# Reordered start-up and first row block: norms, unit-row transposes, hi/lo splits and mask loads over all engines

A Trainium2 kernel in raw Bass, reviewed for correctness before it was run.

## The reference

~~~python
import numpy as np
import jax
import jax.numpy as jnp
def _softmax(x, axis=-1):
    return jax.nn.softmax(x, axis=axis)
def _gelu(x):
    return jax.nn.gelu(x, approximate=True)
def _silu(x):
    return jax.nn.silu(x)
def _sigmoid(x):
    return jax.nn.sigmoid(x)
def _layernorm(x, axis=-1, eps=1e-05):
    m = jnp.mean(x, axis=axis, keepdims=True)
    v = jnp.var(x, axis=axis, keepdims=True)
    return (x - m) / jnp.sqrt(v + eps)
def _scatter_add(tgt, idx, src, axis=0):
    return tgt.at[idx].add(src)
def _segment_sum(src, seg, n):
    return jax.ops.segment_sum(src, seg, n)
kernel_name = 'mk_adj_resnorm_d2_adj_r2_215f1f'
def setup_inputs(seed: int=0):
    np.random.seed(seed)
    _w = jnp.asarray
    def _rec_inputs():
        import jax
        import jax.numpy as jnp
        _gk = jax.random.key(seed)
        x = -0.000929 + 1 * jax.random.normal(jax.random.fold_in(_gk, 1), (4096, 128), jnp.float32)
        _w = (1.0 + jnp.arange(4096, dtype=jnp.float32)) ** (-0.5)
        _w = _w / _w.mean()
        _pij = jnp.clip(0.000488281 * _w[:, None] * _w[None, :], 0.0, 1.0)
        _a = jax.random.uniform(jax.random.fold_in(_gk, 2), (4096, 4096)) < _pij
        _a = jnp.logical_or(_a, jnp.eye(4096, dtype=bool))
        _af = _a.astype(jnp.float32)
        adj = _af
        return (x, adj)
    x, adj = _rec_inputs()
    def _L0_gnn_setup():
        import jax, jax.numpy as jnp
        import numpy as np
        N = 4096
        D = 128
        EDGE_P = 0.005
        key = jax.random.key(seed)
        kx, ka, kb = jax.random.split(key, 3)
        x = jax.random.normal(kx, (N, D), dtype=jnp.float32)
        adj = (jax.random.uniform(ka, (N, N)) < EDGE_P).astype(jnp.float32)
        adj = jnp.maximum(adj, jnp.eye(N, dtype=jnp.float32))
        beta = jax.random.uniform(kb, (1,), dtype=jnp.float32)
        return {'x': x, 'adj': adj, 'beta': beta}
    _L0_gnn_all = _L0_gnn_setup()
    _L0_gnn_in = {k: v for k, v in _L0_gnn_all.items() if k in ('beta',)}
    del _L0_gnn_all
    def _L1_gnn_setup():
        import jax, jax.numpy as jnp
        import numpy as np
        N = 5000
        IN_C = 128
        OUT_C = 128
        key = jax.random.key(seed)
        k1, k2, k3 = jax.random.split(key, 3)
        x = jax.random.normal(k1, (N, IN_C), dtype=jnp.float32)
        edge_index = jax.random.uniform(k2, (N, N), dtype=jnp.float32)
        limit = float(np.sqrt(6.0 / (IN_C + OUT_C)))
        weight = jax.random.uniform(k3, (IN_C, OUT_C), dtype=jnp.float32, minval=-limit, maxval=limit)
        return {'x': x, 'edge_index': edge_index, 'weight': weight}
    _L1_gnn_all = _L1_gnn_setup()
    _L1_gnn_in = {k: v for k, v in _L1_gnn_all.items() if k in ('weight',)}
    del _L1_gnn_all
    return {'x': x, 'adj': adj, 'L0_gnn_beta': _L0_gnn_in['beta'], 'L1_gnn_weight': _L1_gnn_in['weight']}
def reference(x, adj, L0_gnn_beta, L1_gnn_weight):
    import jax
    import jax.numpy as jnp
    def _L0_gnn_ref(x, adj, beta):
        import jax, jax.numpy as jnp
        import numpy as np
        N = 4096
        D = 128
        EDGE_P = 0.005
        norm2 = jnp.linalg.norm(x, axis=1, keepdims=True)
        cos = beta[0] * (x @ x.T) / (norm2 @ norm2.T + 1e-07)
        masked = cos + (1.0 - adj) * -1000000000.0
        P = jax.nn.softmax(masked, axis=1)
        return P @ x
    def _L1_gnn_ref(x, edge_index, weight):
        import jax, jax.numpy as jnp
        import numpy as np
        N = 5000
        IN_C = 128
        OUT_C = 128
        support = jnp.matmul(x, weight)
        output = jnp.matmul(edge_index, support)
        return output
    x = _layernorm(x + _L0_gnn_ref(x, adj, L0_gnn_beta), axis=-1)
    x = _layernorm(x + _L1_gnn_ref(x, adj, L1_gnn_weight), axis=-1)
    return x
_drawn_inputs = setup_inputs
def setup_inputs(seed=0):
    import zlib
    import numpy as np
    out = dict(_drawn_inputs(seed))
    spreads = {}
    factors = {}
    for name, (base, spread) in spreads.items():
        noise = np.random.default_rng([zlib.crc32(name.encode()), seed]).standard_normal(out[name].shape)
        drawn = base * np.exp(spread * noise) if base else spread * noise
        out[name] = jnp.asarray(drawn.astype(out[name].dtype))
    for name, factor in factors.items():
        out[name] = (out[name] * factor).astype(out[name].dtype)
    return out
~~~

## The kernel before

This version passed the check below.

Parts that the change does not touch are left out, as marked.

~~~python
from contextlib import ExitStack
import concourse.bass as bass
from concourse import mybir
F32 = mybir.dt.float32
F16 = mybir.dt.float16
U8 = mybir.dt.uint8
U16 = mybir.dt.uint16
F8 = mybir.dt.float8e4
I32 = mybir.dt.int32
ALU = mybir.AluOpType
ACT = mybir.ActivationFunctionType
AX = mybir.AxisListType
RMAX = bass.bass_isa.ReduceOp.max
P = 128
EPS_LN = 1e-5
EPS_COS = 1e-7
def resnorm_graph_kernel(nc, x, adj, beta, weight, x1_dram, x1p_dram, q_dram, adj8_dram, out):
    N, D = x.shape
    BI = 512
    NB = N // BI
    IT = BI // P
    NT = N // P
    NP = NT // 2
    NPAIR = NB * NP
    LAG = 3
    RING = 4
    XC = 2 * D + 1
    HB = BI // 2
    HT = IT // 2
    NC = 4
    CT = NT // NC
    MP = 4
    FIRST = [(0, 1), (1, 1), (2, 2)]
    EPRE = 2.0 ** 5
    ECAST = 2.0 ** 10
    LSC = 2.0 ** 11
    USC = 2.0 ** 15
    assert D == P and NP % RING == 0
    with ExitStack() as ctx:
        def sb(name, shape, dt):
            return ctx.enter_context(nc.sbuf_tensor(name, shape, dt))
        def sem(name):
            return ctx.enter_context(nc.semaphore(name))
# ... lines 44 to 46 left out
        E = sb("E", [P, RING, 2, BI], F32)
# ... lines 48 to 56 left out
        w_sb = sb("w_sb", [P, D], F32)
        ident = sb("ident", [P, P], F32)
        n2 = sb("n2", [P, NT], F32)
        rn = sb("rn", [P, NT], F32)
# ... lines 61 to 76 left out
        x1p_all = uT[:, :, :].rearrange("p a (t d) -> p (a t) d", d=2 * D)
        x1p_last = x1p_all[:, NT - IT:NT, :].rearrange("p t (a d) -> p t a d", d=D)
        e_flat = E[:, :, :, :].rearrange("p s a i -> p (s a i)")
        stage = e_flat[:, 0:6 * BI].rearrange("p (s t d) -> p s t d", s=2, d=3 * D)
# ... lines 81 to 88 left out
        psum = ctx.enter_context(nc.psum_tensor("psum", [P, 8, 512], F32))
        S = [psum[:, 2 * s:2 * s + 2, :] for s in range(2)]
        O = [psum[:, 4 + t, :] for t in range(IT)]
        BT = [psum[:, s, :] for s in range(2)]
        C = [psum[:, 2 + s, :] for s in range(2)]
        BT_half = [BT[1], O[0]]
        C_half = [C[1], O[1]]
        x_in = [sem(f"x_in{c}") for c in range(NC)]
        w_in = sem("w_in")
        beta_in = sem("beta_in")
        piece_cast = [sem(f"piece_cast{c}") for c in range(MP)]
        piece_in = [sem(f"piece_in{c}") for c in range(MP)]
        first_cast = [sem(f"first_cast{f}") for f in range(len(FIRST))]
        first_in = [sem(f"first_in{f}") for f in range(len(FIRST))]
        xres_in = sem("xres_in")
        consts = sem("consts")
        q_filled = sem("q_filled")
        q_moved = sem("q_moved")
        q_stored = sem("q_stored")
        q_row_in = sem("q_row_in")
# ... lines 109 to 115 left out
        rn_done = sem("rn_done")
        norms = sem("norms")
        ext_step = sem("ext_step")
        ext_turned = sem("ext_turned")
# ... lines 120 to 128 left out
        uT_hi = sem("uT_hi")
        uT_lo = sem("uT_lo")
        s_filled = sem("s_filled")
        e_done = sem("e_done")
# ... lines 133 to 138 left out
        o_read = sem("o_read")
        chain = sem("chain")
        stats_done = sem("stats_done")
        rstd_done = sem("rstd_done")
        shift_done = sem("shift_done")
        x1_done = sem("x1_done")
        x1_stored = sem("x1_stored")
        x1_hi = sem("x1_hi")
        x1_split = sem("x1_split")
        x1p_stored = sem("x1p_stored")
        x1p_in = [sem(f"x1p_in{g}") for g in range(4)]
# ... lines 150 to 168 left out
        PW = N // MP
# ... lines 170 to 179 left out
        def last_block(b):
            return isinstance(b, int) and b == NB - 1
        def later(b):
            return not isinstance(b, int) or b > 0
        def x1_parts(b):
            return x1p_last if last_block(b) else x1p
        UG = NT // 4
        def u_bank(g):
            return 4 + g % 4
        def chunk(c):
            return slice(c * CT, (c + 1) * CT)
        def uT_out(part, g):
            return uT[:, part, g * 512:(g + 1) * 512].rearrange("q (c p a) -> q c a p", c=2, a=2)
        def uT_in(g):
            return psum[:, u_bank(g), :].rearrange("q (c a p) -> q c a p", c=2, a=2)
        q_turned = psum[0:NT, 7, 0:P]
        ext_turn = psum[0:NT, 2, 0:P]
        rows_turn = psum[:, 3, 0:NT]
        @block.sync
        def _(sp):
            for c in range(NC):
                half = slice(c * CT // 2, (c + 1) * CT // 2)
                sp.dma_start(rows_in_twos(xfull)[:, half, :], x_c[:, half, :]).then_inc(x_in[c], 16)
            sp.dma_start(rows_in_twos(xres[:, :, :]), x_v[0]).then_inc(xres_in, 16)
            def load_mask(b):
                if b == NB - 2:
                    sp.wait_ge(uT_filled, UG)
                if b == NB - 1:
                    sp.wait_ge(x_lo, NC)
                for c in range(MP):
                    if b == 0 and c == 0:
                        for f, (k, n) in enumerate(FIRST):
                            sp.wait_ge(first_cast[f], 16)
                            sp.dma_start_transpose(adjT[:, 0, k:k + n, :],
                                                   first_piece(adj8_v, f).bitcast(U16)).then_inc(first_in[f], 16)
                        continue
                    sp.wait_ge(piece_cast[c], pieces_in(b, c))
                    if pieces_in(b, c) > 16:
                        sp.wait_ge(piece_in[c], pieces_in(b - 1, c))
                    sp.dma_start_transpose(adjT[:, b, c * NP // MP:(c + 1) * NP // MP, :],
                                           piece(adj8_v, b, c).bitcast(U16)).then_inc(piece_in[c], 16)
            load_mask(0)
            sp.wait_ge(q_moved, 1)
            sp.dma_start(q_v, q_T[:, :]).then_inc(q_stored, 16)
            sp.wait_ge(q_stored, 16)
            def load_q_row(b):
                if b > 0:
                    sp.wait_ge(masked, NP * b)
                    sp.wait_ge(q_row_in, 16 * b)
                sp.dma_start(q_row[:, :], q_dram[0:1, b * BI:(b + 1) * BI].to_broadcast([P, BI])).then_inc(q_row_in, 16)
            def store_x1(b):
                sp.wait_ge(x1_done, b + 1)
                sp.dma_start(x1_v[b], x1[:, :, :]).then_inc(x1_stored, 16)
            def store_x1p(b):
                sp.wait_ge(x1_split, b + 1)
                sp.dma_start(x1p_v[b], x1p[:, :, :, :].rearrange("p t a d -> p t (a d)")).then_inc(x1p_stored, 16)
            def load_xres(b):
                sp.dma_start(rows_in_twos(xres[:, :, :]), x_v[b]).then_inc(xres_in, 16)
            load_q_row(0)
            load_mask(1)
            for b in range(1, NB):
                load_q_row(b)
                if b + 1 < NB:
                    load_mask(b + 1)
                store_x1(b - 1)
                load_xres(b)
                if b < NB - 1:
                    store_x1p(b - 1)
            sp.wait_ge(s_filled, NPAIR)
            sp.wait_ge(x1p_stored, 16 * (NB - 2))
            for g in range(3):
                s = slice(g * NT // 4, (g + 1) * NT // 4)
                sp.dma_start(x1p_all[:, s, :], x1p_l[:, s, :]).then_inc(x1p_in[g], 16)
            store_x1p(NB - 2)
            sp.wait_ge(x1p_stored, 16 * (NB - 1))
# ... lines 255 to 278 left out
            sp.wait_ge(y_half_stored, 32)
        @block.gpsimd
        def _(pool):
            nc.gpsimd.memset(ident[:, :], 0.0).then_inc(consts, 1)
            nc.gpsimd.memset(xaug[:, :, D:D + 1], 1.0).then_inc(consts, 1)
            nc.gpsimd.memset(half_pow[:, :], -0.5).then_inc(consts, 1)
            nc.gpsimd.memset(ext[:, :], 0.0).then_inc(consts, 1)
            pool.wait_ge(consts, 4)
            nc.gpsimd.affine_select(out=ident[:, :], in_=ident[:, :], compare_op=ALU.not_equal, fill=1.0,
                                    base=0, pattern=[[-1, P]], channel_multiplier=1).then_inc(consts, 1)
            def cast(k):
                b, c = divmod(k, MP)
                if k == 2:
                    pool.wait_ge(first_in[k], 16)
                elif k > 2:
                    pool.wait_ge(piece_in[(k - 2) % MP], pieces_in(*divmod(k - 2, MP)))
                pool.dma_start(piece(adj8_v, b, c), piece(adj_v, b, c)).then_inc(piece_cast[c], 16)
            def cast_first(f):
                pool.dma_start(first_piece(adj8_v, f), first_piece(adj_v, f)).then_inc(first_cast[f], 16)
            def inverse_norms(c):
                pool.wait_ge(n2_done, c + 1)
                nc.gpsimd.tensor_tensor(rn[:, chunk(c)], n2[:, chunk(c)], half_pow[:, chunk(c)],
                                        ALU.pow).then_inc(rn_done, 1)
            pool.wait_ge(x_in[1], 16)
            cast_first(0)
            cast_first(1)
            inverse_norms(0)
            cast_first(2)
            cast(1)
            inverse_norms(1)
            inverse_norms(2)
            inverse_norms(3)
            for k in range(2, 2 * MP + 2):
                cast(k)
            def power(done, o, n):
                pool.wait_ge(stats_done, done)
                nc.gpsimd.tensor_tensor(rstd[:, o:o + n], rstd[:, o:o + n], half_pow[:, 0:n], ALU.pow).then_inc(rstd_done, 1)
            for b in range(NB - 1):
                power(b + 1, 0, IT)
                for k in range((b + 2) * MP + 2, (b + 3) * MP + 2):
                    if k < NB * MP:
                        cast(k)
                pool.wait_ge(x1_hi, b + 1)
                nc.gpsimd.tensor_tensor(x1p[:, :, 1, :], x1[:, :, :], x1p[:, :, 0, :],
                                        ALU.subtract).then_inc(x1_split, 1)
            power(NB, 0, IT)
            for r in range(NB - 1):
                power(NB + r + 1, IT * (r % 2), IT)
            for half in range(2):
                power(2 * NB + half, IT + half * HT, HT)
        @block.scalar
        def _(act):
            act.dma_start(col(C_B), beta.rearrange("(a b) -> a b", a=1).to_broadcast([P, 1])).then_inc(beta_in, 16)
            act.dma_start(w_sb[:, :], weight).then_inc(w_in, 16)
            for c in range(1, NC):
                act.wait_ge(x_in[c], 16)
                for t in range(c * CT + CT // 2, (c + 1) * CT):
                    last = nc.scalar.activation(work[:, t, :], xfull[:, t, :], ACT.Square, accum_out=n2[:, t:t + 1])
                last.then_inc(squares_a, 1)
            def uT_hi_part(g):
                act.wait_ge(uT_filled, g + 1)
                nc.scalar.activation(uT_out(0, g), uT_in(g), ACT.Copy).then_inc(uT_hi, 1)
            for g in range(UG // 2):
                uT_hi_part(g)
            act.wait_ge(beta_ready, 2)
            act.wait_ge(flag_set, 1)
            small = act.value_load(flag[0:1, 0:1], min_val=0, max_val=1)
            def exp_pair(b, m):
                n = b * NP + m
                act.wait_ge(s_filled, n + 1)
                act.wait_ge(scaled, (n + 1) * small + 1)
                if later(b) or m >= RING:
                    act.wait_ge(lo_done, n - RING + 1)
                nc.scalar.activation(E[:, m % RING, :, :], S[m % 2], ACT.Exp,
                                     bias=col(C_BB), scale=col(C_BS)).then_inc(e_done, 1)
            def split_hi(b, m):
                n = b * NP + m
                act.wait_ge(masked, n + 1)
                if later(b) or m >= RING:
                    act.wait_ge(pv_done, n - RING + 1)
                nc.scalar.activation(eh[:, m % RING, :, :], E[:, m % RING, :, :], ACT.Copy,
                                     scale=ECAST).then_inc(hi_done, 1)
            def xaug_hi(c):
                act.wait_ge(xs_step, 5)
                nc.scalar.activation(xaug[:, chunk(c), 0:D], xfull[:, chunk(c), :], ACT.Copy,
                                     scale=col(C_XS)).then_inc(x_hi, 1)
            def read_out(b):
                if later(b):
                    act.wait_ge(o_read, 2 * b)
                for half in range(2):
# ... lines 369 to 372 left out
                    nc.scalar.activation(o_lo[:, half * HT:(half + 1) * HT, :],
                                         psum[:, 4 + half * HT:4 + (half + 1) * HT, D:XC],
                                         ACT.Copy).then_inc(o_lo_read, 1)
            def normalise(b, ts):
                if 0 in ts:
                    act.wait_ge(shift_done, b + 1)
                    if later(b):
                        act.wait_ge(x1_stored, 16 * b)
                        act.wait_ge(x1_split, b)
                for t in ts:
                    last = nc.scalar.activation(x1[:, t, :], h[:, t, :], ACT.Identity, bias=shift[:, t:t + 1],
                                                scale=rstd[:, t:t + 1])
                if IT - 1 in ts:
                    last.then_inc(x1_done, 1)
            def split_x1_hi(b):
                act.wait_ge(x1_done, b + 1)
                if later(b) and not last_block(b):
                    act.wait_ge(x1p_stored, 16 * b)
                nc.scalar.activation(x1_parts(b)[:, :, 0, :], x1[:, :, :], ACT.Copy).then_inc(x1_hi, 1)
            for m in range(NP):
                exp_pair(0, m)
                if m % 2 == 0 and m < 2 * NC:
                    xaug_hi(m // 2)
                if m in (1, 2):
                    uT_hi_part(UG // 2 + 2 * m - 2)
                    uT_hi_part(UG // 2 + 2 * m - 1)
                if m > 0:
                    split_hi(0, m - 1)
            for b in range(1, NB):
                for m in range(NP):
                    if m == LAG:
                        read_out(b - 1)
                    exp_pair(b, m)
                    split_hi(b, m - 1)
                    if m in (11, 12, 13, 14):
                        normalise(b - 1, [m - 11])
                    if m == 15:
                        split_x1_hi(b - 1)
            split_hi(NB, -1)
            read_out(NB - 1)
            normalise(NB - 1, range(IT))
            act.wait_ge(s_filled, NPAIR)
            split_x1_hi(NB - 1)
            for r in range(NB - 1):
                act.wait_ge(agg_done, r + 1)
                if r > 1:
# ... lines 419 to 426 left out
        def _(dve):
            dve.wait_ge(beta_in, 16)
            nc.vector.tensor_scalar_mul(col(C_BS), col(C_B), 1.0 / (USC * USC)).then_inc(beta_ready, 1)
            nc.vector.tensor_scalar(col(C_BB), col(C_B), -1.0, col(C_B), ALU.mult, ALU.min).then_inc(beta_ready, 1)
            def sum_squares(c):
                dve.wait_ge(x_in[c], 16)
                for t in range(c * CT, c * CT + (CT if c == 0 else CT // 2)):
                    last = nc.vector.tensor_tensor_reduce(out=work[:, t, :], in0=xfull[:, t, :], in1=xfull[:, t, :],
# ... lines 435 to 437 left out
            def clamp(c):
# ... lines 439 to 441 left out
                nc.vector.tensor_scalar_max(n2[:, chunk(c)], n2[:, chunk(c)], 1e-36).then_inc(n2_done, 1)
            def unit_rows(c):
                dve.wait_ge(rn_done, c + 1)
                nc.vector.scalar_tensor_tensor(out=work[:, chunk(c), :], in0=xfull[:, chunk(c), :], scalar=USC,
                                               in1=rn[:, chunk(c)].unsqueeze(2).to_broadcast([P, CT, D]),
                                               op0=ALU.mult, op1=ALU.mult).then_inc(u_done, 1)
            def uT_lo_part(g):
                dve.wait_ge(uT_hi, g + 1)
                nc.vector.tensor_tensor(uT_out(1, g), uT_in(g), uT_out(0, g), ALU.subtract).then_inc(uT_lo, 1)
            def partition_extremes():
                dve.wait_ge(n2_done, NC)
                dve.wait_ge(consts, 5)
                nc.vector.tensor_scalar_mul(neg[:, :], n2[:, :], -1.0).then_inc(ext_step, 1)
                nc.vector.reduce_max(ext[:, 0:1], n2[:, :], AX.X).then_inc(ext_step, 1)
                dve.wait_ge(ext_step, 1)
                nc.vector.reduce_max(ext[:, 1:2], neg[:, :], AX.X).then_inc(ext_step, 1)
            def extremes():
                dve.wait_ge(ext_turned, 1)
                nc.vector.reduce_max(ext_all[:, :], ext_turn, AX.X).then_inc(ext_step, 1)
                dve.wait_ge(ext_step, 4)
                nc.vector.tensor_copy(ext_rows[:, :], ext_all[:, :].to_broadcast([NT, P])).then_inc(ext_spread, 1)
            def scales():
                dve.wait_ge(rows_turned, 1)
                nc.vector.tensor_copy(sc[:, C_G0:C_G1 + 1], rows_turn[:, 0:2]).then_inc(maxima, 1)
                dve.wait_ge(maxima, 1)
                nc.vector.tensor_scalar(flag[:, :], col(C_G1), -2.0, None, ALU.is_gt).then_inc(flag_set, 1)
                px = col(C_PX).bitcast(I32)
                nc.vector.tensor_scalar(px, col(C_G0).bitcast(I32), 0x7F800000, 1, ALU.bitwise_and,
# ... lines 470 to 472 left out
                dve.wait_ge(flag_set, 1)
                nc.vector.tensor_copy(col(C_T2), flag[:, :]).then_inc(scaled, 1)
                dve.wait_ge(xs_step, 2)
                nc.vector.tensor_scalar(px, px, 0x7F800000, None, ALU.bitwise_and).then_inc(xs_step, 1)
                dve.wait_ge(xs_step, 3)
                nc.vector.tensor_scalar_mul(col(C_XI), col(C_PX), 2.0 ** -14).then_inc(xs_step, 1)
                dve.wait_ge(xs_step, 4)
                nc.vector.reciprocal(col(C_XS), col(C_XI)).then_inc(xs_step, 1)
            sum_squares(0)
            clamp(0)
            sum_squares(1)
            clamp(1)
            sum_squares(2)
            unit_rows(0)
            clamp(2)
            sum_squares(3)
            clamp(3)
            partition_extremes()
            unit_rows(1)
            extremes()
            uT_lo_part(0)
            scales()
            uT_lo_part(1)
            unit_rows(2)
            uT_lo_part(2)
            small = dve.value_load(flag[0:1, 0:1], min_val=0, max_val=1)
            uT_lo_part(3)
            dve.wait_ge(rn_done, NC)
            nc.vector.reciprocal(q[:, :], rn[:, :]).then_inc(norms, 1)
            unit_rows(3)
            dve.wait_ge(q_filled, 1)
            nc.vector.tensor_copy(q_T[:, :], q_turned).then_inc(q_moved, 1)
            def add_small_term(b, m):
                n = b * NP + m
                dve.wait_ge(s_filled, n + 1)
                dve.wait_ge(q_row_in, 16 * (b + 1))
                if later(b) or m >= RING:
                    dve.wait_ge(lo_done, n - RING + 1)
                for a in range(2):
                    num, den = E[:, m % RING, a, 0:HB], E[:, m % RING, a, HB:BI]
                    for half in range(2):
# ... lines 514 to 532 left out
            def mask_pair(b, m):
                n = b * NP + m
                dve.wait_ge(e_done, n + 1)
                if not later(b) and m < 3:
                    dve.wait_ge(first_in[m], 16)
                elif m == 0:
                    dve.wait_ge(piece_in[0], 16 * b)
                elif m % (NP // MP) == 0:
                    dve.wait_ge(piece_in[m // (NP // MP)], 16 * (b + 1))
                e = E[:, m % RING, :, :]
                nc.vector.scalar_tensor_tensor(out=e, in0=e, scalar=EPRE, in1=mask_bytes(b, m), op0=ALU.mult,
                                               op1=ALU.min).then_inc(masked, 1)
            def split_lo(b, m):
                n = b * NP + m
                dve.wait_ge(hi_done, n + 1)
                s = m % RING
                nc.vector.scalar_tensor_tensor(out=el[:, s, :, :], in0=E[:, s, :, :], scalar=ECAST, in1=eh[:, s, :, :],
                                               op0=ALU.mult, op1=ALU.subtract).then_inc(lo_done, 1)
            def moments(src, o, ts, base):
                for t in ts:
                    last = nc.vector.bn_stats(stats[:, o + t, :], src(t))
                if IT - 1 in ts:
                    last.then_inc(chain, 1)
            def combine(o, base, n=IT, order=chain):
                dve.wait_ge(order, base + 1)
                s_ = slice(o, o + n)
                nc.vector.tensor_tensor(tmp[:, 0, s_], stats[:, s_, 1], stats[:, s_, 4], ALU.add)
                nc.vector.tensor_tensor(tmp[:, 1, s_], stats[:, s_, 1], stats[:, s_, 4], ALU.subtract)
                nc.vector.tensor_tensor(tmp[:, 2, s_], stats[:, s_, 2], stats[:, s_, 5], ALU.add).then_inc(order, 1)
            def scale_eps(scale):
                return EPS_LN * scale if scale < 1.0 else EPS_LN * LSC * LSC
            def mean_var(o, base, n=IT, order=chain, scale=1.0):
                s_ = slice(o, o + n)
                dve.wait_ge(order, base + 2)
# ... lines 567 to 569 left out
                nc.vector.tensor_scalar_mul(mean[:, s_], tmp[:, 0, s_], 0.5).then_inc(order, 1)
            def variance(o, base, n=IT, order=chain):
                s_ = slice(o, o + n)
                dve.wait_ge(order, base + 3)
                nc.vector.tensor_tensor(rstd[:, s_], tmp[:, 1, s_], tmp[:, 2, s_], ALU.add).then_inc(stats_done, 1)
            def read_out(b):
                if later(b):
                    dve.wait_ge(x1_done, b)
                for half in range(2):
                    t = slice(half * HT, (half + 1) * HT)
                    dve.wait_ge(o_lo_read, 2 * b + half + 1)
                    nc.vector.tensor_tensor(h[:, t, :], psum[:, 4 + half * HT:4 + (half + 1) * HT, 0:D],
                                            o_lo[:, t, 1:D + 1], ALU.add).then_inc(o_read, 1)
                nc.vector.reciprocal(rden[:, :], o_lo[:, :, 0]).then_inc(chain, 1)
            def scale_den(b):
                dve.wait_ge(chain, 6 * b + 1)
                nc.vector.tensor_scalar_mul(rden[:, :], rden[:, :], col(C_XI)).then_inc(chain, 1)
            def residual(b, ts):
                dve.wait_ge(o_read, 2 * (b + 1))
                dve.wait_ge(chain, 6 * b + 2)
                dve.wait_ge(xres_in, 16 * (b + 1))
                for t in ts:
                    last = nc.vector.scalar_tensor_tensor(out=h[:, t, :], in0=h[:, t, :], scalar=rden[:, t:t + 1],
                                                          in1=xres[:, t, :], op0=ALU.mult, op1=ALU.add)
                if IT - 1 in ts:
                    last.then_inc(chain, 1)
            def row_moments(b, ts):
                dve.wait_ge(chain, 6 * b + 3)
                moments(lambda t: h[:, t, :], 0, ts, 6 * b + 3)
            def row_shift(b):
                dve.wait_ge(rstd_done, b + 1)
                nc.vector.scalar_tensor_tensor(out=shift[:, :], in0=mean[:, 0:IT], scalar=-1.0, in1=rstd[:, 0:IT],
                                               op0=ALU.mult, op1=ALU.mult).then_inc(shift_done, 1)
            def norm_stats(b):
                combine(0, 6 * b + 3)
                mean_var(0, 6 * b + 3, scale=1.0 / (LSC * LSC))
                variance(0, 6 * b + 3)
            def xaug_lo(c):
                dve.wait_ge(x_hi, c + 1)
                nc.vector.scalar_tensor_tensor(out=xaug[:, chunk(c), D + 1:XC], in0=xfull[:, chunk(c), :],
                                               scalar=col(C_XS), in1=xaug[:, chunk(c), 0:D], op0=ALU.mult,
                                               op1=ALU.subtract).then_inc(x_lo, 1)
            def layer(tiny):
                for m in range(NP):
                    if tiny:
                        add_small_term(0, m)
                    mask_pair(0, m)
                    if m % 2 == 0 and m < 2 * NC:
                        xaug_lo(m // 2)
                    if m in (1, 2):
                        uT_lo_part(UG // 2 + 2 * m - 2)
                        uT_lo_part(UG // 2 + 2 * m - 1)
                    if m > 0:
                        split_lo(0, m - 1)
                def block_of_rows(b):
                    for m in range(NP):
                        if m == LAG:
                            read_out(b - 1)
                        if tiny:
                            add_small_term(b, m)
                        mask_pair(b, m)
                        split_lo(b, m - 1)
                        if m == 3:
                            scale_den(b - 1)
                        if m in (4, 5):
                            residual(b - 1, range(2 * m - 8, 2 * m - 6))
                        if m in (6, 7):
                            row_moments(b - 1, range(2 * m - 12, 2 * m - 10))
                        if m == 8:
                            norm_stats(b - 1)
                        if m == 10:
                            row_shift(b - 1)
                if tiny:
                    with dve.Fori(1, NB) as b:
                        block_of_rows(b)
                else:
                    for b in range(1, NB):
                        block_of_rows(b)
                split_lo(NB, -1)
            with dve.If(small < 1):
                layer(False)
            with dve.Else():
                layer(True)
            b = NB - 1
            read_out(b)
            scale_den(b)
            residual(b, range(IT))
            row_moments(b, range(IT))
            norm_stats(b)
            row_shift(b)
            dve.wait_ge(x1_hi, NB)
            nc.vector.tensor_tensor(x1p_last[:, :, 1, :], x1[:, :, :], x1p_last[:, :, 0, :],
                                    ALU.subtract).then_inc(x1_split, 1)
            def normalise_rows(slot, ts):
                st = stage[:, slot, :, :]
                for t in ts:
                    o = IT * slot + t
                    last = nc.vector.tensor_scalar(st[:, t, 2 * D:3 * D], st[:, t, D:2 * D], mean[:, o:o + 1],
                                                   rstd[:, o:o + 1], ALU.subtract, ALU.mult)
                last.then_inc(y_done, 1)
            for r in range(NB - 1):
                slot = r % 2
# ... lines 672 to 688 left out
            for half in range(2):
# ... lines 690 to 703 left out
                normalise_rows(1, ts)
        @block.tensor
        def _(pe):
            pe.wait_ge(consts, 5)
            def turn_unit_rows(g):
                pe.wait_ge(u_done, g * 4 // CT + 1)
                if g > 3:
                    pe.wait_ge(uT_lo, g - 3)
                for t in range(4):
                    last = nc.tensor.transpose(psum[:, u_bank(g), t * P:(t + 1) * P], work[:, 4 * g + t, :], ident[:, :])
                last.then_inc(uT_filled, 1)
            turn_unit_rows(0)
            turn_unit_rows(1)
            pe.wait_ge(ext_step, 3)
            nc.tensor.transpose(ext_turn, ext[:, :], ident[:, :]).then_inc(ext_turned, 1)
            turn_unit_rows(2)
            pe.wait_ge(ext_spread, 1)
            nc.tensor.transpose(rows_turn, ext_rows[:, :], ident[0:NT, 0:NT]).then_inc(rows_turned, 1)
            turn_unit_rows(3)
            def scores(b, m):
                n = b * NP + m
                if later(b) or m >= 2:
                    pe.wait_ge(e_done, n - 1)
                i = b * BI
                hi, li = uT[:, 0, bass.ds(i, BI)], uT[:, 1, bass.ds(i, BI)]
                for a in range(2):
                    cols = slice(2 * P * m + a, 2 * P * (m + 1), 2)
                    o = S[m % 2][:, a, :]
                    hj, lj = uT[:, 0, cols], uT[:, 1, cols]
                    nc.tensor.matmul(o, hj, hi, start=True, stop=False)
                    nc.tensor.matmul(o, hj, li, start=False, stop=False)
                    last = nc.tensor.matmul(o, lj, hi, start=False, stop=True)
                last.then_inc(s_filled, 1)
            def weigh(n, m, read=None):
                pe.wait_ge(lo_done, n + 1)
                s = m % RING
                order = [(a, t) for t in range(IT) for a in range(2)] if m == NP - 1 else \
                    [(a, t) for a in range(2) for t in range(IT)]
                for a, t in order:
                    j = 2 * m + a
                    if read is not None and a == 0 and t == 0:
                        pe.wait_ge(o_read, 2 * read - 1)
                    if read is not None and a == 0 and t == HT:
                        pe.wait_ge(o_read, 2 * read)
                    cols = slice(t // 2 * HB + t % 2, (t // 2 + 1) * HB, 2)
                    start, stop = j == 0, j == NT - 1
                    def hi():
                        return nc.tensor.matmul(O[t][:, 0:XC], eh[:, s, a, cols], xaug[:, j, :],
                                                start=start, stop=stop)
                    def lo():
                        return nc.tensor.matmul(O[t][:, 0:D + 1], el[:, s, a, cols], xaug[:, j, 0:D + 1],
                                                start=False, stop=False)
                    if stop:
# ... lines 757 to 763 left out
                last.then_inc(pv_done, 1)
            def weigh_lagged(b, m):
                weigh(b * NP + m - LAG, (m - LAG) % NP)
            for m in range(NP):
                if m // 2 < UG:
                    pe.wait_ge(uT_lo, m // 2 + 1)
                if m == 1:
                    pe.wait_ge(maxima, 1)
                scores(0, m)
                if m in (1, 2):
                    turn_unit_rows(UG // 2 + 2 * m - 2)
                    if m == 2:
                        pe.wait_ge(q_moved, 1)
                    turn_unit_rows(UG // 2 + 2 * m - 1)
                if m == 0:
                    pe.wait_ge(norms, 1)
                    pe.wait_ge(uT_lo, 4)
                    nc.tensor.transpose(q_turned, q[:, :], ident[:, :]).then_inc(q_filled, 1)
                if m == LAG:
                    pe.wait_ge(uT_lo, UG)
                if m >= LAG:
                    if (m - LAG) % (CT // 2) == 0:
                        pe.wait_ge(x_lo, (m - LAG) // (CT // 2) + 1)
                    weigh_lagged(0, m)
            pe.wait_ge(w_in, 16)
            with pe.Fori(1, NB) as b:
                for m in range(NP):
                    scores(b, m)
                    if m == LAG + 1:
                        weigh(b * NP, 0, read=b)
                    if m != LAG:
                        weigh_lagged(b, m)
            for m in range(LAG):
                weigh_lagged(NB, m)
            def aggregate(r, tiles, out, cols=slice(0, BI)):
                for j in tiles:
                    for part in range(2):
                        last = nc.tensor.matmul(out, x1p_all[:, j, part * D:(part + 1) * D], adj_cols(r, j, cols),
                                                start=j == 0 and part == 0, stop=j == NT - 1 and part == 1)
                return last
            def weights(r, out, ts, n):
                pe.wait_ge(sum_moved, n)
                if r > 1:
                    pe.wait_ge(c_read, r - 1)
                for k, t in enumerate(ts):
                    cols = slice(t // 2 * HB + t % 2, (t // 2 + 1) * HB, 2)
                    last = nc.tensor.matmul(out[:, k * P:(k + 1) * P], sumT[:, r % 2, cols], w_sb[:, :],
                                            start=True, stop=True)
                last.then_inc(c_done, 1)
            pe.wait_ge(e_done, NPAIR)
            for c in range(MP):
                pe.wait_ge(piece_in[c], pieces_in(NB - 1, c))
            for g in range(4):
                pe.wait_ge(x1p_in[g], 16)
                aggregate(0, range(g * NT // 4, min((g + 1) * NT // 4, NT - IT)), BT[0])
            aggregate(1, range(0, NT - IT), BT[1])
            pe.wait_ge(x1_split, NB)
            aggregate(0, range(NT - IT, NT), BT[0]).then_inc(agg_done, 1)
            aggregate(1, range(NT - IT, NT), BT[1]).then_inc(agg_done, 1)
# ... lines 823 to 829 left out
            aggregate(r, range(NT // 4, NT), BT_half[0][:, 0:HB], slice(0, HB)).then_inc(half_summed, 1)
            pe.wait_ge(o_read, 2 * NB)
            aggregate(r, range(0, NT // 2), BT_half[1][:, 0:HB], slice(HB, BI))
            weights(r, C_half[0], range(0, HT), NB)
            aggregate(r, range(NT // 2, NT), BT_half[1][:, 0:HB], slice(HB, BI)).then_inc(half_summed, 1)
            weights(r, C_half[1], range(HT, IT), NB + 1)
def kernel(x, adj, L0_gnn_beta, L1_gnn_weight):
# ... lines 837 to 840 left out
    N, D = x.shape
    arrays = {"in_x": x, "in_adj": adj, "in_beta": L0_gnn_beta, "in_weight": L1_gnn_weight}
    arrays = {k: np.ascontiguousarray(v) for k, v in arrays.items()}
    aps = [nc.dram_tensor(k, v.shape, mybir.dt.from_np(v.dtype), kind="ExternalInput").ap() for k, v in arrays.items()]
    x1_dram = nc.dram_tensor("x1_rows", (N, D), F32).ap()
    x1p_dram = nc.dram_tensor("x1_parts", (N, 2 * D), F16).ap()
    q_dram = nc.dram_tensor("norms", (1, N), F32).ap()
    adj8_dram = nc.dram_tensor("adj_bytes", (N, N), F8).ap()
    out = nc.dram_tensor("out", (N, D), F32, kind="ExternalOutput").ap()
# ... lines 850 to 852 left out
~~~

## The change

The change shortens the path to the first score and evens out the load of the first row block. Only two groups of unit rows are turned before the scores begin; the hi/lo splits of groups 2 to 7 are spread over pairs 0 to 2 on ScalarE and VectorE, and the scaled `xaug` chunks move to pairs 0, 4, 7 and 10. The norm row is turned through bank 4 and moved by VectorE inside the layer. The low half of `x1` goes from GpSimd to VectorE, and the residual load is issued earlier behind a `chain` wait.

~~~diff
--- before.py
+++ after.py
@@ -185,29 +185,30 @@
             return x1p_last if last_block(b) else x1p
         UG = NT // 4
         def u_bank(g):
             return 4 + g % 4
+        XAUG_AT = (0, 4, 7, 10)
         def chunk(c):
             return slice(c * CT, (c + 1) * CT)
         def uT_out(part, g):
             return uT[:, part, g * 512:(g + 1) * 512].rearrange("q (c p a) -> q c a p", c=2, a=2)
         def uT_in(g):
             return psum[:, u_bank(g), :].rearrange("q (c a p) -> q c a p", c=2, a=2)
-        q_turned = psum[0:NT, 7, 0:P]
+        q_turned = psum[0:NT, 4, 0:P]
         ext_turn = psum[0:NT, 2, 0:P]
         rows_turn = psum[:, 3, 0:NT]
         @block.sync
         def _(sp):
             for c in range(NC):
                 half = slice(c * CT // 2, (c + 1) * CT // 2)
                 sp.dma_start(rows_in_twos(xfull)[:, half, :], x_c[:, half, :]).then_inc(x_in[c], 16)
             sp.dma_start(rows_in_twos(xres[:, :, :]), x_v[0]).then_inc(xres_in, 16)
-            def load_mask(b):
+            def load_mask(b, cs=range(MP)):
                 if b == NB - 2:
                     sp.wait_ge(uT_filled, UG)
                 if b == NB - 1:
                     sp.wait_ge(x_lo, NC)
-                for c in range(MP):
+                for c in cs:
                     if b == 0 and c == 0:
                         for f, (k, n) in enumerate(FIRST):
                             sp.wait_ge(first_cast[f], 16)
                             sp.dma_start_transpose(adjT[:, 0, k:k + n, :],
@@ -233,17 +234,20 @@
             def store_x1p(b):
                 sp.wait_ge(x1_split, b + 1)
                 sp.dma_start(x1p_v[b], x1p[:, :, :, :].rearrange("p t a d -> p t (a d)")).then_inc(x1p_stored, 16)
             def load_xres(b):
+                sp.wait_ge(chain, 6 * b - 3)
                 sp.dma_start(rows_in_twos(xres[:, :, :]), x_v[b]).then_inc(xres_in, 16)
             load_q_row(0)
             load_mask(1)
             for b in range(1, NB):
                 load_q_row(b)
                 if b + 1 < NB:
-                    load_mask(b + 1)
+                    load_mask(b + 1, range(MP // 2))
+                load_xres(b)
+                if b + 1 < NB:
+                    load_mask(b + 1, range(MP // 2, MP))
                 store_x1(b - 1)
-                load_xres(b)
                 if b < NB - 1:
                     store_x1p(b - 1)
             sp.wait_ge(s_filled, NPAIR)
             sp.wait_ge(x1p_stored, 16 * (NB - 2))
@@ -298,18 +302,16 @@
             def inverse_norms(c):
                 pool.wait_ge(n2_done, c + 1)
                 nc.gpsimd.tensor_tensor(rn[:, chunk(c)], n2[:, chunk(c)], half_pow[:, chunk(c)],
                                         ALU.pow).then_inc(rn_done, 1)
-            pool.wait_ge(x_in[1], 16)
+            inverse_norms(0)
             cast_first(0)
             cast_first(1)
-            inverse_norms(0)
+            inverse_norms(1)
             cast_first(2)
-            cast(1)
-            inverse_norms(1)
             inverse_norms(2)
             inverse_norms(3)
-            for k in range(2, 2 * MP + 2):
+            for k in range(1, 2 * MP + 2):
                 cast(k)
             def power(done, o, n):
                 pool.wait_ge(stats_done, done)
                 nc.gpsimd.tensor_tensor(rstd[:, o:o + n], rstd[:, o:o + n], half_pow[:, 0:n], ALU.pow).then_inc(rstd_done, 1)
@@ -317,11 +319,8 @@
                 power(b + 1, 0, IT)
                 for k in range((b + 2) * MP + 2, (b + 3) * MP + 2):
                     if k < NB * MP:
                         cast(k)
-                pool.wait_ge(x1_hi, b + 1)
-                nc.gpsimd.tensor_tensor(x1p[:, :, 1, :], x1[:, :, :], x1p[:, :, 0, :],
-                                        ALU.subtract).then_inc(x1_split, 1)
             power(NB, 0, IT)
             for r in range(NB - 1):
                 power(NB + r + 1, IT * (r % 2), IT)
             for half in range(2):
@@ -337,10 +336,10 @@
                 last.then_inc(squares_a, 1)
             def uT_hi_part(g):
                 act.wait_ge(uT_filled, g + 1)
                 nc.scalar.activation(uT_out(0, g), uT_in(g), ACT.Copy).then_inc(uT_hi, 1)
-            for g in range(UG // 2):
-                uT_hi_part(g)
+            uT_hi_part(0)
+            uT_hi_part(1)
             act.wait_ge(beta_ready, 2)
             act.wait_ge(flag_set, 1)
             small = act.value_load(flag[0:1, 0:1], min_val=0, max_val=1)
             def exp_pair(b, m):
@@ -390,24 +389,26 @@
                     act.wait_ge(x1p_stored, 16 * b)
                 nc.scalar.activation(x1_parts(b)[:, :, 0, :], x1[:, :, :], ACT.Copy).then_inc(x1_hi, 1)
             for m in range(NP):
                 exp_pair(0, m)
-                if m % 2 == 0 and m < 2 * NC:
-                    xaug_hi(m // 2)
-                if m in (1, 2):
-                    uT_hi_part(UG // 2 + 2 * m - 2)
-                    uT_hi_part(UG // 2 + 2 * m - 1)
-                if m > 0:
+                if m in XAUG_AT:
+                    xaug_hi(XAUG_AT.index(m))
+                if m == 1:
+                    split_hi(0, 0)
+                if m < LAG:
+                    uT_hi_part(2 * m + 2)
+                    uT_hi_part(2 * m + 3)
+                if m > 1:
                     split_hi(0, m - 1)
             for b in range(1, NB):
                 for m in range(NP):
                     if m == LAG:
                         read_out(b - 1)
                     exp_pair(b, m)
                     split_hi(b, m - 1)
-                    if m in (11, 12, 13, 14):
-                        normalise(b - 1, [m - 11])
-                    if m == 15:
+                    if m in (11, 12, 13):
+                        normalise(b - 1, {11: [0, 1], 12: [2], 13: [3]}[m])
+                    if m == 14:
                         split_x1_hi(b - 1)
             split_hi(NB, -1)
             read_out(NB - 1)
             normalise(NB - 1, range(IT))
@@ -480,29 +481,28 @@
                 nc.vector.reciprocal(col(C_XS), col(C_XI)).then_inc(xs_step, 1)
             sum_squares(0)
             clamp(0)
             sum_squares(1)
+            sum_squares(2)
             clamp(1)
-            sum_squares(2)
             unit_rows(0)
+            sum_squares(3)
             clamp(2)
-            sum_squares(3)
             clamp(3)
             partition_extremes()
+            uT_lo_part(0)
+            extremes()
             unit_rows(1)
-            extremes()
-            uT_lo_part(0)
             scales()
             uT_lo_part(1)
-            unit_rows(2)
-            uT_lo_part(2)
-            small = dve.value_load(flag[0:1, 0:1], min_val=0, max_val=1)
-            uT_lo_part(3)
             dve.wait_ge(rn_done, NC)
             nc.vector.reciprocal(q[:, :], rn[:, :]).then_inc(norms, 1)
+            unit_rows(2)
+            small = dve.value_load(flag[0:1, 0:1], min_val=0, max_val=1)
             unit_rows(3)
-            dve.wait_ge(q_filled, 1)
-            nc.vector.tensor_copy(q_T[:, :], q_turned).then_inc(q_moved, 1)
+            def move_norms():
+                dve.wait_ge(q_filled, 1)
+                nc.vector.tensor_copy(q_T[:, :], q_turned).then_inc(q_moved, 1)
             def add_small_term(b, m):
                 n = b * NP + m
                 dve.wait_ge(s_filled, n + 1)
                 dve.wait_ge(q_row_in, 16 * (b + 1))
@@ -603,24 +603,34 @@
             def norm_stats(b):
                 combine(0, 6 * b + 3)
                 mean_var(0, 6 * b + 3, scale=1.0 / (LSC * LSC))
                 variance(0, 6 * b + 3)
+            def split_x1_lo(b):
+                dve.wait_ge(x1_hi, b + 1)
+                dst = x1_parts(b)
+                nc.vector.tensor_tensor(dst[:, :, 1, :], x1[:, :, :], dst[:, :, 0, :], ALU.subtract).then_inc(x1_split, 1)
             def xaug_lo(c):
                 dve.wait_ge(x_hi, c + 1)
                 nc.vector.scalar_tensor_tensor(out=xaug[:, chunk(c), D + 1:XC], in0=xfull[:, chunk(c), :],
                                                scalar=col(C_XS), in1=xaug[:, chunk(c), 0:D], op0=ALU.mult,
                                                op1=ALU.subtract).then_inc(x_lo, 1)
             def layer(tiny):
                 for m in range(NP):
+                    if tiny and m == 0:
+                        move_norms()
                     if tiny:
                         add_small_term(0, m)
                     mask_pair(0, m)
-                    if m % 2 == 0 and m < 2 * NC:
-                        xaug_lo(m // 2)
-                    if m in (1, 2):
-                        uT_lo_part(UG // 2 + 2 * m - 2)
-                        uT_lo_part(UG // 2 + 2 * m - 1)
-                    if m > 0:
+                    if not tiny and m == 0:
+                        move_norms()
+                    if m == 1:
+                        split_lo(0, 0)
+                    if m < LAG:
+                        uT_lo_part(2 * m + 2)
+                        uT_lo_part(2 * m + 3)
+                    if m in XAUG_AT:
+                        xaug_lo(XAUG_AT.index(m))
+                    if m > 1:
                         split_lo(0, m - 1)
                 def block_of_rows(b):
                     for m in range(NP):
                         if m == LAG:
@@ -638,8 +648,10 @@
                         if m == 8:
                             norm_stats(b - 1)
                         if m == 10:
                             row_shift(b - 1)
+                        if m == 14:
+                            split_x1_lo(b - 1)
                 if tiny:
                     with dve.Fori(1, NB) as b:
                         block_of_rows(b)
                 else:
@@ -656,11 +668,9 @@
             residual(b, range(IT))
             row_moments(b, range(IT))
             norm_stats(b)
             row_shift(b)
-            dve.wait_ge(x1_hi, NB)
-            nc.vector.tensor_tensor(x1p_last[:, :, 1, :], x1[:, :, :], x1p_last[:, :, 0, :],
-                                    ALU.subtract).then_inc(x1_split, 1)
+            split_x1_lo(b)
             def normalise_rows(slot, ts):
                 st = stage[:, slot, :, :]
                 for t in ts:
                     o = IT * slot + t
@@ -712,15 +722,13 @@
                 for t in range(4):
                     last = nc.tensor.transpose(psum[:, u_bank(g), t * P:(t + 1) * P], work[:, 4 * g + t, :], ident[:, :])
                 last.then_inc(uT_filled, 1)
             turn_unit_rows(0)
-            turn_unit_rows(1)
             pe.wait_ge(ext_step, 3)
             nc.tensor.transpose(ext_turn, ext[:, :], ident[:, :]).then_inc(ext_turned, 1)
-            turn_unit_rows(2)
+            turn_unit_rows(1)
             pe.wait_ge(ext_spread, 1)
             nc.tensor.transpose(rows_turn, ext_rows[:, :], ident[0:NT, 0:NT]).then_inc(rows_turned, 1)
-            turn_unit_rows(3)
             def scores(b, m):
                 n = b * NP + m
                 if later(b) or m >= 2:
                     pe.wait_ge(e_done, n - 1)
@@ -769,19 +777,8 @@
                     pe.wait_ge(uT_lo, m // 2 + 1)
                 if m == 1:
                     pe.wait_ge(maxima, 1)
                 scores(0, m)
-                if m in (1, 2):
-                    turn_unit_rows(UG // 2 + 2 * m - 2)
-                    if m == 2:
-                        pe.wait_ge(q_moved, 1)
-                    turn_unit_rows(UG // 2 + 2 * m - 1)
-                if m == 0:
-                    pe.wait_ge(norms, 1)
-                    pe.wait_ge(uT_lo, 4)
-                    nc.tensor.transpose(q_turned, q[:, :], ident[:, :]).then_inc(q_filled, 1)
-                if m == LAG:
-                    pe.wait_ge(uT_lo, UG)
                 if m >= LAG:
                     if (m - LAG) % (CT // 2) == 0:
                         pe.wait_ge(x_lo, (m - LAG) // (CT // 2) + 1)
                     weigh_lagged(0, m)
~~~

## The check

The check is the build for the chip, then a run in the instruction-level simulator with its race detector on. The run must end, and the outputs must be finite and agree with the reference within bounds. The ways it can end:

A. it passes
B. a data race: two accesses to the same memory (SBUF, PSUM or DRAM) that nothing orders, a PSUM bank conflict among them
C. a semaphore race: a wait that different increments can meet, or an increment or clear that is not ordered with a wait and can change what the wait sees
D. deadlock or hang: instructions wait on each other for ever, whether the build finds the cycle, the simulator stops, or the run times out
E. NaN or inf turns up in an output or on the way
F. wrong values: finite, but they differ from the reference by more than the check allows
G. a read of memory that was never written or still holds another tile's data, or an access out of bounds
H. the build refuses the kernel: no space, an operand or instruction that the hardware rules do not allow, or a check of the builder such as low-precision accumulation
I. the chip stops the program with an error

## The review, before the run

Sizes: N = 4096, so NT = 32, UG = 8, CT = 8, NP = 16, NB = 8, LAG = 3.

**PE transposes against their consumers (least trusted).** The old PE stream turned groups 0 to 3 before the scores and groups 4 to 7 at m = 1 and 2. The new stream has `turn_unit_rows(0)`, the `ext` transpose, `turn_unit_rows(1)`, the `rows_turn` transpose, then the loop. The hunk in the loop goes from 19 lines to 8 and adds none. It removes the `if m in (1, 2)` calls, the `q_turned` transpose and the wait on `uT_lo, UG`. The omitted PE lines are unchanged and lie inside `weigh` and the closing aggregation, so no other place turns a group.

`uT_filled` is raised once per `turn_unit_rows`, so it ends at 2. ScalarE now runs `uT_hi_part(2 * m + 2)` for m < LAG. At m = 0 that is group 2, and `act.wait_ge(uT_filled, g + 1)` asks for 3. SP also asks for `uT_filled, UG`, which is 8.

`q_filled` was raised only by `nc.tensor.transpose(q_turned, q[:, :], ident[:, :]).then_inc(q_filled, 1)`. That line is gone, while `move_norms` keeps `dve.wait_ge(q_filled, 1)`. Both arms of the `If` call it at m = 0.

**Trace.**
- PE issues `scores(0,0)`, `scores(0,1)` and `scores(0,2)`. `scores(0,3)` needs `e_done` 2.
- ScalarE does `exp_pair(0,0)` and `xaug_hi(0)`, then waits for `uT_filled` 3. `e_done` stays at 1.
- VectorE, with the flag at 0, does `mask_pair(0,0)` and then waits for `q_filled`. With the flag at 1 it waits there before the first mask.
- SP finishes `load_mask(0)` and waits on `q_moved, 1`.
- GpSimd reaches `cast(6)`, which needs `piece_in[0]` from `load_mask(1)`, behind SP's wait.

All five engines stand still and nothing can release them.

**Can something fail before the stall?**
- `clamp(1)` after `sum_squares(2)`: both sums run on the same in-order engine and write different columns of `n2`. The ScalarE halves are still counted by `squares_a`. Safe.
- `unit_rows(c)` overwrites `work` behind `rn_done`, hence behind `n2_done`, hence behind both square sums. Safe.
- `uT_lo_part(0)` before `extremes()`: needs `uT_hi` 1, from group 0, from `u_done` 1. PE then needs `ext_step` 3, already issued by `partition_extremes`. No early cycle.
- Groups 0 and 1 both need `u_done` 1 and use banks 4 and 5. ScalarE reads first, then VectorE through `uT_hi`. Safe.
- Banks 2 and 3 hold `ext_turn` and `rows_turn`; `scores(0,1)` waits for `maxima`. Safe.
- `scores(0,2)` reuses banks 0 and 1 after `e_done` 1 and reads group 1 after `uT_lo` 2. It reads nothing unwritten.
- GpSimd without `x_in[1]`: `inverse_norms(0)` waits on `n2_done`, and the casts write DRAM guarded by `first_cast` and `piece_cast`. Safe.
- Build: `XAUG_AT`, `move_norms` and `split_x1_lo` are in scope. With a loop register, `x1_parts` picks `x1p`. No new operand form appears.

**Beyond the stall.** `load_xres(b)` waits for `chain` at 6b-3. That is the third increment for block b-1, the residual that reads `xres`, so it is correct. The wait `uT_lo, UG` also guarded banks 4 to 7 before `weigh` writes `O`. VectorE now runs `split_lo(0,0)` before `uT_lo_part(4)` to `uT_lo_part(7)`, so `lo_done` 1 does not cover those reads. Restoring the transposes alone would leave a PSUM hazard, but the run never gets there.

Chances: A 1%, B 2%, C 1%, D 94%, E 0%, F 0.5%, G 0.5%, H 1%, I 0%.

Forecast: D

## The result

The version deadlocked.

~~~text
DeadlockException: Deadlock detected!
simulate(): machine quiescent with 23 timeline(s) still parked — deadlock:
  core 0 I-2077: parked on SemWait { wait: SyncWait { sync_type: semaphore, id: 122, ant_name: Some("q_filled"), wait_mode: sem_ge_imm, wait_value: Some(1), wait_reg: None }, receive_overhead_ns: 7 }
  core 0 I-2079: parked on DeviceAcquire { device: Engine { engine: DVE, component: WAIT_STAGE }, role: OTHER, parts: DeviceParts { mask: 65535, mode: 0 } }
  core 0 I-2081: parked on DeviceAcquire { device: Engine { engine: DVE, component: WAIT_STAGE }, role: OTHER, parts: DeviceParts { mask: 65535, mode: 0 } }
  core 0 I-2083: parked on DeviceAcquire { device: Engine { engine: DVE, component: WAIT_STAGE }, role: OTHER, parts: DeviceParts { mask: 65535, mode: 0 } }
  core 0 I-2085: parked on DeviceAcquire { device: Engine { engine: DVE, component: WAIT_STAGE }, role: OTHER, parts: DeviceParts { mask: 65535, mode: 0 } }
  core 0 I-306: parked on SemWait { wait: SyncWait { sync_type: semaphore, id: 110, ant_name: Some("piece_in0"), wait_mode: sem_ge_imm, wait_value: Some(16), wait_reg: None }, receive_overhead_ns: 8 }
  core 0 I-433: parked on SemWait { wait: SyncWait { sync_type: semaphore, id: 145, ant_name: Some("uT_filled"), wait_mode: sem_ge_imm, wait_value: Some(3), wait_reg: None }, receive_overhead_ns: 8 }
  core 0 I-435: parked on DeviceAcquire { device: Engine { engine: Activation, component: WAIT_STAGE }, role: OTHER, parts: DeviceParts { mask: 65535, mode: 0 } }
  core 0 I-5504: parked on DeviceAcquire { device: Engine { engine: PE, component: WAIT_STAGE }, role: OTHER, parts: DeviceParts { mask: 65535, mode: 0 } }
  core 0 I-5504: parked on SemWait { wait: SyncWait { sync_type: semaphore, id: 149, ant_name: Some("e_done"), wait_mode: sem_ge_imm, wait_value: Some(2), wait_reg: None }, receive_overhead_ns: 29 }
  core 0 I-5505: parked on DeviceAcquire { device: Engine { engine: PE, component: WAIT_STAGE }, role: OTHER, parts: DeviceParts { mask: 65535, mode: 0 } }
  core 0 I-5506: parked on DeviceAcquire { device: Engine { engine: PE, component: WAIT_STAGE }, role: OTHER, parts: DeviceParts { mask: 65535, mode: 0 } }
  core 0 I-5507: parked on DeviceAcquire { device: Engine { engine: PE, component: WAIT_STAGE }, role: OTHER, parts: DeviceParts { mask: 65535, mode: 0 } }
  core 0 I-5508: parked on DeviceAcquire { device: Engine { engine: PE, component: WAIT_STAGE }, role: OTHER, parts: DeviceParts { mask: 65535, mode: 0 } }
[cut]
~~~

## The repair

A later version passed the same check. Against the failing version:

~~~diff
--- before.py
+++ after.py
@@ -772,18 +772,27 @@
                 last.then_inc(pv_done, 1)
             def weigh_lagged(b, m):
                 weigh(b * NP + m - LAG, (m - LAG) % NP)
             for m in range(NP):
                 if m // 2 < UG:
                     pe.wait_ge(uT_lo, m // 2 + 1)
                 if m == 1:
                     pe.wait_ge(maxima, 1)
                 scores(0, m)
+                if m == 1:
+                    pe.wait_ge(norms, 1)
+                    nc.tensor.transpose(q_turned, q[:, :], ident[:, :]).then_inc(q_filled, 1)
+                    pe.wait_ge(q_moved, 1)
+                if m < LAG:
+                    turn_unit_rows(2 * m + 2)
+                    turn_unit_rows(2 * m + 3)
+                if m == LAG:
+                    pe.wait_ge(uT_lo, UG)
                 if m >= LAG:
                     if (m - LAG) % (CT // 2) == 0:
                         pe.wait_ge(x_lo, (m - LAG) // (CT // 2) + 1)
                     weigh_lagged(0, m)
             pe.wait_ge(w_in, 16)
             with pe.Fori(1, NB) as b:
                 for m in range(NP):
                     scores(b, m)
                     if m == LAG + 1:
~~~

## Why

**The fault.** The change moved or kept the waits for six groups of unit rows and moved the one for the norm row, and it removed the PE instructions that meet those waits.

In the version before, the PE score loop held `turn_unit_rows(UG // 2 + 2 * m - 2)`, its twin at `- 1`, and `nc.tensor.transpose(q_turned, q[:, :], ident[:, :]).then_inc(q_filled, 1)`. The preamble also held `turn_unit_rows(2)` and `turn_unit_rows(3)`. The change deletes all of these and writes no replacement in the PE block.

**Counts.**
- Each `turn_unit_rows` raises `uT_filled` once. Two calls remain, so it ends at 2. ScalarE asks for up to 8 and SP asks for 8.
- `q_filled` has no increment left in the printed code, and `move_norms` asks for 1.

**Code order of waiters and producers.**
- PE: `turn_unit_rows(0)`, the `ext` transpose, `turn_unit_rows(1)`, the `rows_turn` transpose, then `scores(0, 0)` to `scores(0, 2)`. Next is `scores(0, 3)`, which waits for `e_done` n - 1 = 2.
- ScalarE: `exp_pair(0, 0)` makes `e_done` 1. After `xaug_hi(0)` comes `uT_hi_part(2)`, which waits for `uT_filled` 3. The second `e_done` would come from `exp_pair(0, 1)`, after that wait.
- VectorE: `move_norms()` at m = 0 waits for `q_filled` 1.
- SP: after `load_mask(0)` it waits for `q_moved`, whose only increment follows VectorE's wait. `load_mask(1)` comes after that.
- GpSimd: `cast(6)` waits for `piece_in[0]` 16, which `load_mask(1)` would supply.

At the root this is two missing producers. PE, SP and GpSimd are held up behind ScalarE and VectorE.

**The message.** It names `q_filled` 1, `uT_filled` 3, `e_done` 2 and `piece_in0` 16, which are these waits. SP's wait does not appear in the part printed before the cut.

The `e_done` value of 2 also fixes the arm. With the flag at 1, `exp_pair(0, 0)` would need `scaled` 2, while the printed lines of `scales()` give 1 and `move_norms()` precedes `add_small_term`. PE would then have stopped at `e_done` 1, so the run took the flag-0 arm.

**The repair.**
- `turn_unit_rows(2 * m + 2)` and `turn_unit_rows(2 * m + 3)` under `if m < LAG:` turn groups 2 to 7 and bring `uT_filled` to 8.
- The `q_turned` transpose at m = 1, with its wait on `norms`, supplies `q_filled`. It stands after `scores(0, 1)`, which has no `e_done` wait, so by the code PE reaches it in both arms; the runs shown do not cover the flag-1 arm.

These lines restore the producers, so they cure the fault and do not merely silence the check. By the code, either group without the other would still hang (not run).

Two further lines guard memory and do not release the deadlock:
- `pe.wait_ge(q_moved, 1)` keeps group 4 out of bank 4 until the norm row has been copied out.
- `pe.wait_ge(uT_lo, UG)` keeps `weigh` out of banks 4 to 7. VectorE runs `split_lo(0, 0)` before `uT_lo_part(4)` to `uT_lo_part(7)`, so `lo_done` 1 does not cover those reads.

What the check reports without either guard is not run.

The mask split, the earlier `load_xres`, `split_x1_lo` on VectorE and the new `XAUG_AT` places stay as they were, and the later version passed with them.

## On a chip

It would hang on a chip too: by the printed code no instruction raises `q_filled`, and `uT_filled` stops at 2. The Trainium skill's page "Debugging Trainium Hangs" lists unsatisfiable semaphore waits as a cause of hangs; such an execute ends at the timeout with `NRT_TIMEOUT` or status 1204. No chip run is shown.

## The review in hindsight

The review was right, and the deciding step was to count producers against the moved waits: "`uT_filled` is raised once per `turn_unit_rows`, so it ends at 2", set against ScalarE's request for 3. It made the same test for `q_filled`. It also read the PE hunk header, 19 lines down to 8 with none added, to rule out a new home for the transposes.

Its trace predicted all four semaphore waits visible in the tool text and gave each a place that the code bears out: `q_filled` on VectorE, `uT_filled` 3 on ScalarE, `e_done` 2 on PE, and `piece_in[0]` on GpSimd at `cast(6)`. It did not give the value 16 for the last one.

Its remark that the wait on `uT_lo, UG` was also needed fits the repair, which restores that wait along with the transposes. No run shows that hazard alone. One gap does not change the outcome: the trace's PE and ScalarE lines hold for the flag-0 arm, which ran. With the flag at 1, ScalarE would stop at `scaled` 2 in `exp_pair(0, 0)` and PE at `e_done` 1 in `scores(0, 2)`.

## What to carry to other kernels

When a change reschedules work over several engines, list each semaphore it touches and compare the total increments left in the new code with the largest value any engine waits for. Do this first for every deleted line that raises a semaphore, directly or through a helper it calls, as `turn_unit_rows` does: a wait that stays needs a producer in the new code, kept or newly written, that can run before it. Sufficient totals do not rule out a cycle, so trace the order as well. When deleted lines also held waits, ask what memory each one protected, because restoring only the producers brings back the progress but not the guard.
